# A change to a kernel

A Trainium2 kernel in raw Bass. Each change is traced through the code before it is run; then its result is given, and at the end why.

## The inputs

The reference program's inputs, by name, type and shape:

~~~text
L0_attn_hidden_states: float32 [2, 512, 256]
L0_attn_W_qkvz: float32 [256, 12288]
L0_attn_W_ba: float32 [256, 64]
L0_attn_conv_weight: float32 [8192, 4]
L0_attn_A_log: float32 [32]
L0_attn_dt_bias: float32 [32]
L0_attn_norm_weight: float32 [128]
L0_attn_W_out: float32 [4096, 256]
L0_ffn_router_w: float32 [256, 8]
L0_ffn_w_gate: float32 [8, 256, 128]
L0_ffn_w_up: float32 [8, 256, 128]
L0_ffn_w_down: float32 [8, 128, 256]
L0_ffn_sw_gate: float32 [256, 256]
L0_ffn_sw_up: float32 [256, 256]
L0_ffn_sw_down: float32 [256, 256]
~~~

## The kernel

This version passes the check below. Parts that the changes do not touch are left out, as marked.

~~~python
from contextlib import ExitStack
import concourse.bass as bass
from concourse import mybir
F32 = mybir.dt.float32
ALU = mybir.AluOpType
ACT = mybir.ActivationFunctionType
AX = mybir.AxisListType
P = 128
NK, R, D = 16, 2, 128
NV = NK * R
B, S, H = 2, 512, 256
UNITS = B * S // P
CH = S // P
KT = H // P
M = UNITS * R
HW = 2 * D + 2 * R * D
TAPS = 4
# ... lines 18 to 37 stand in the diff
        for kind in ("state", "solve", "local", "update"):
            if (kind == "state" and c == 0) or (kind == "update" and c == CH - 1):
                continue
            for b in range(B):
                job[kind, b * CH + c] = k
                k += 1
    assert k == OUTPUT
    return job
# ... lines 46 to 59 left out
    def did(self, ins):
        ins.then_inc(self.sem, 1)
        self.k += 1
        return self.k
    def wait(self, k=None):
        self.eng.wait_ge(self.sem, self.base + (self.k if k is None else k))
def build(nc, x_in, w_qkvz, w_ba, conv_w, a_log, dt_bias, norm_w, w_out, router_w, w_gate, w_up, w_down,
          sw_gate, sw_up, sw_down, out, decay_rows, raw_blocks, inv_blocks):
    xf = x_in.rearrange("b (c p) h -> p (b c) h", p=P)
    of = out.rearrange("b (c p) h -> p (b c) h", p=P)
    with ExitStack() as ctx:
        def sb(name, shape):
            return ctx.enter_context(nc.sbuf_tensor(name, shape, F32))
        def sem(name):
            return ctx.enter_context(nc.semaphore(name))
        bank = [ctx.enter_context(nc.psum_tensor(f"bank{i}", [P, 512], F32)) for i in range(8)]
        ring_a, ring_b = bank[:4], bank[4:]
        ident = sb("ident", [P, P])
# ... lines 78 to 82 left out
        minus_half = sb("minus_half", [P, M])
# ... lines 84 to 86 left out
        acc = sb("acc", [P, UNITS, H])
        xnT = sb("xnT", [P, KT, UNITS * P])
# ... lines 89 to 110 left out
        khat, kqT, attn = ([t[:, i] for i in range(2)] for t in (khat2, kqT2, attn2))
        v = sb("v", [P, M, D])
        gz = sb("gz", [P, M, D])
        dec2 = sb("dec2", [P, 2, M, P])
        dec, decn = dec2[:, 0], dec2[:, 1]
        nmat = sb("nmat", [P, M, P])
        n16 = sb("n16", [P, M, P])
# ... lines 118 to 122 left out
        UT0 = sb("UT0", [P, 2, M, P])
        U0, T0 = UT0[:, 0], UT0[:, 1]
        Xm = sb("Xm", [P, M, P])
        U1 = sb("U1", [P, M, P])
        T1 = sb("T1", [P, M, P])
        U2 = U1
        st = sb("st", [P, B, R * D])
        w_ = sb("w_", [P, B, R, D])
        vn = sb("vn", [P, B, R, D])
        vd = sb("vd", [P, B, R, D])
# ... lines 133 to 158 stand in the diff
            "filled_a", "filled_b", "pro_filled", "pro_dve", "pro_act", "pro_pool", "gates_ready",
            "taps_qk_ready", "taps_v_ready", "sc_a_ready", "sc_b_ready", "tap_done", "tanh_done", "act_done", "sq_done", "ss_done", "rr_done",
# ... lines 161 to 168 stand in the diff
        def filled_a(eng, h, kind, i):
            eng.wait_ge(s["filled_a"], h * JOBS_A + job_a(h, kind, i) + 2)
        def drained_from_a(eng, h, kind, i):
            eng.wait_ge(drained_a[i], h * (JOBS_A // 4) + job_a(h, kind, i) // 4 + 2)
        def free_a(eng, h, kind, i):
            eng.wait_ge(drained_a[i], h * (JOBS_A // 4) + job_a(h, kind, i) // 4 + 1)
        def filled_b(eng, n, j):
            eng.wait_ge(s["filled_b"], n * JOBS_B + j + 2)
# ... lines 177 to 183 left out
        def _(sp):
            sp.dma_start(X, xf).then_inc(s["x_loaded"], 16)
            sp.dma_start(U1[:, 0, :].rearrange("p (k c) -> p k c", k=KT), w_ba.rearrange("(k p) c -> p k c", p=P)
                         ).then_inc(s["params_loaded"], 16)
            sp.dma_start(U1[:, 1, 0:NV], a_log.rearrange("(a h) -> a h", a=1).to_broadcast([P, NV])
                         ).then_inc(s["params_loaded"], 16)
            sp.dma_start(U1[:, 1, NV:2 * NV], dt_bias.rearrange("(a h) -> a h", a=1).to_broadcast([P, NV])
                         ).then_inc(s["params_loaded"], 16)
            sp.dma_start(T1[0:64, 0:TAPS, :].rearrange("t a p -> t (a p)"),
                         conv_w.rearrange("(t p) a -> t (p a)", p=P)).then_inc(s["params_loaded"], 16)
            sp.dma_start(normw[:], norm_w.rearrange("(p a) -> p a", a=1)).then_inc(s["params_loaded"], 16)
            sp.wait_ge(s["gates_ready"], 1)
            sp.dma_start(decay_rows, Xm[0:NV, 0:UNITS, :].rearrange("h u i -> h (u i)")
                         ).then_inc(s["rows_stored"], 16)
            sp.wait_ge(s["rows_stored"], 16)
            def columns(h, at, width):
                return w_qkvz[:, bass.ds(h * HW + at, width)].rearrange("(k p) c -> p k c", p=P)
            def load_qk(h, first=False):
                if not first:
                    filled_a(sp, h - 1, QKJ, 3)
                sp.dma_start(Wqk[:], columns(h, 0, 2 * D)).then_inc(s["wqk_loaded"], 16)
            def load_v(h, first=False):
                if not first:
                    filled_a(sp, h - 1, VJ, 3)
                sp.dma_start(Wv[:], columns(h, 2 * D, R * D)).then_inc(s["wv_loaded"], 16)
            def load_z(h):
                filled_b(sp, h - 1, OUTJ[3])
                sp.dma_start(Wz[:], columns(h, 2 * D + R * D, R * D)).then_inc(s["wz_loaded"], 16)
                sp.dma_start(Wo[:], w_out[bass.ds(h * R * D, R * D), :].rearrange("(r p) c -> p r c", p=P)
                             ).then_inc(s["wo_loaded"], 16)
            def load_rows(h, first=False):
                if not first:
                    for g in range(4):
                        drained_from_a(sp, h - 1, GRAM, g)
                for r in range(R):
                    sp.dma_start(dec.rearrange("p (u r) i -> p u r i", r=R)[:, :, r, :],
                                 decay_rows[bass.ds(h * R + r, 1), :].rearrange("h (u i) -> h u i", u=UNITS)
                                 .to_broadcast([P, UNITS, P])).then_inc(s["rows_loaded"], 16)
            def blocks_out(h):
                sp.wait_ge(s["nmat_done"], (h + 1) * 4)
                for k in range(NB):
                    sp.dma_start(raw_blocks[k].rearrange("m j i -> j m i"),
                                 nmat[k * BLK:(k + 1) * BLK, :, k * BLK:(k + 1) * BLK]
                                 ).then_inc(s["raw_stored"], 16)
                sp.wait_ge(s["raw_stored"], (h + 1) * 16 * NB)
                sp.dma_start(nblk[:], raw_blocks.rearrange("k m j i -> (k m) j i")).then_inc(s["raw_loaded"], 16)
            def blocks_back(h):
                sp.wait_ge(s["base_done"], (h + 1) * 2)
                sp.dma_start(inv_blocks[1].rearrange("k m c i -> (k m) c i"), tblk[:]).then_inc(s["inv_stored"], 16)
                sp.dma_start(inv_blocks[0].rearrange("k m c i -> (k m) c i"), ublk[:]).then_inc(s["inv_stored"], 16)
                sp.wait_ge(s["inv_stored"], (h + 1) * 32)
                for i, dst, said in ((1, T0, "t0_loaded"), (0, U0, "u0_loaded")):
                    for k in range(NB):
                        sp.dma_start(dst[k * BLK:(k + 1) * BLK, :, k * BLK:(k + 1) * BLK],
# ... lines 238 to 254 left out
            blocks_out(0)
            load_rows(1)
            blocks_back(0)
            with sp.Fori(0, (NK - 2) // 2) as pair:
                for parity in range(2):
                    body(pair * 2 + parity, True, True)
            body(NK - 2, True, False)
# ... lines 262 to 294 stand in the diff
            st_ = Steps(po, s["pro_pool"])
            st_.did(po.memset(ident[:], 0.0))
            st_.did(po.memset(ones[:], 1.0))
            st_.did(po.memset(merge16[:], 0.0))
            st_.did(po.memset(merge32[:], 0.0))
            st_.did(po.memset(minus_half[:], -0.5))
            st_.wait()
            st_.did(po.affine_select(out=ident[:], in_=ident[:], compare_op=ALU.not_equal, fill=1.0, base=0,
                                     pattern=[[-1, P]], channel_multiplier=1))
            st_.did(po.affine_select(out=upper[:], in_=ones[:], compare_op=ALU.is_ge, fill=0.0, base=0,
                                     pattern=[[1, P]], channel_multiplier=-1))
            st_.wait()
            st_.did(po.tensor_scalar(below[:], upper[:], -MASKED, MASKED, ALU.mult, ALU.add))
            for m_, size in ((merge16, 16), (merge32, 32)):
                half = m_[:].rearrange("p (b h l) -> p b h l", h=2, l=size)[:, :, 1, :]
                nb = P // (2 * size)
                st_.did(po.memset(half, 1.0))
                st_.wait()
                st_.did(po.affine_select(out=half, in_=half, compare_op=ALU.is_ge, fill=0.0, base=0,
                                         pattern=[[-2 * size, nb], [0, size]], channel_multiplier=1))
                st_.wait()
                st_.did(po.affine_select(out=half, in_=half, compare_op=ALU.is_ge, fill=0.0, base=size - 1,
                                         pattern=[[2 * size, nb], [0, size]], channel_multiplier=-1))
            for e in range(E):
                st_.did(po.memset(rank_w[:, e:e + 1], float(E - e)))
            st_.did(po.memset(U0, 0.0))
            st_.did(po.memset(T0, 0.0))
            st_.did(po.memset(ublk[:], 0.0))
            st_.did(po.memset(acc[:], 0.0))
            for t, value in ((l2_consts[:, 0, 0:UNITS], D), (l2_consts[:, 0, UNITS:M], 1.0),
                             (l2_consts[:, 1, 0:UNITS], 4 * D * L2_EPS), (l2_consts[:, 1, UNITS:M], 4 * L2_EPS),
                             (rms_consts[:, 0], 1.0 / D), (rms_consts[:, 1], 4 * RMS_EPS)):
                st_.did(po.memset(t, float(value)))
            st_.wait()
# ... lines 329 to 337 stand in the diff
                po.tensor_copy(dst[:], scal[:, :, :, bass.ds(h * R, R)]).then_inc(s[said], 1)
            def head_taps_qk(h):
                po.tensor_copy(taps_qk[:, :, 0], convT[:, :, bass.ds(h, 1)].rearrange("p t a -> p (t a)"))
                po.tensor_copy(taps_qk[:, :, 1], convT[:, :, bass.ds(h + NK, 1)].rearrange("p t a -> p (t a)")
                               ).then_inc(s["taps_qk_ready"], 1)
            def head_taps_v(h):
                po.tensor_copy(taps_v[:], convT[:, :, bass.ds(h * R + 2 * NK, R)]).then_inc(s["taps_v_ready"], 1)
            def mask_rows(h):
                po.wait_ge(s["rows_loaded"], (h + 1) * 16 * R)
                po.tensor_tensor(dec, dec, below[:].unsqueeze(1).to_broadcast([P, M, P]), ALU.add
                                 ).then_inc(s["masked"], 1)
            def decays_n(h, n=None):
                po.wait_ge(s["exp_done"], h + 1)
                if n is not None:
                    filled_b(po, n, MERGE + 15)
                po.wait_ge(s["sc_a_ready"], h + 1)
                po.tensor_tensor(decn, dec,
                                 sc_a[:, S_NBETA].rearrange("p u r -> p (u r)").unsqueeze(2).to_broadcast([P, M, P]),
                                 ALU.mult).then_inc(s["decn_done"], 1)
            def qk_rsqrt(h):
                ps = Steps(po, s["rr_step"], h * RR_STEPS)
                po.wait_ge(s["ss_done"], h * 4 + 5)
                ps.did(po.tensor_tensor(rr[:], ss[:], l2_consts[:, 0], ALU.mult))
                ps.wait()
                ps.did(po.tensor_tensor(rr[:], rr[:], l2_consts[:, 1], ALU.add))
                ps.wait()
                po.tensor_tensor(rr[:], rr[:], minus_half[:], ALU.pow).then_inc(s["rr_done"], 1)
            def half_of(t, half):
                return t.rearrange("p (b c x) -> p b c x", b=2, c=2)[:, :, half, :]
            def out_rsqrt(n, half):
                ps = Steps(po, s["rr_out_step"], n * 2 * RR_STEPS + half * RR_STEPS)
                dst = half_of(rr_out[:], half)
                po.wait_ge(s["ss2_done"], n * 4 + 2 * half + 3)
                ps.did(po.tensor_tensor(dst, half_of(ss_out[:], half), half_of(rms_consts[:, 0], half), ALU.mult))
# ... lines 372 to 374 left out
                po.tensor_tensor(dst, dst, half_of(minus_half[:], half), ALU.pow).then_inc(s["rr2_done"], 1)
            def n_parts(h, dst, mask):
                for g in range(4):
                    ms = slice(4 * g, 4 * g + 4)
                    po.tensor_tensor(dst[:, ms], nmat[:, ms], mask[:].unsqueeze(1).to_broadcast([P, 4, P]),
                                     ALU.mult).then_inc(s["n_ready"], 1)
            def gate(n, half):
                for b_ in range(B):
                    drained_from_b(po, n, RJ["local", b_ * CH + 2 * half + 1])
                for k in (2 * half, 2 * half + 1):
# ... lines 385 to 387 left out
                    po.tensor_tensor(core[:, ms], core[:, ms], gz[:, ms], ALU.mult).then_inc(s["x_gated"], 1)
            def scale_out(n, half):
                po.wait_ge(s["rr2_done"], n * 2 + half + 1)
                for k in (2 * half, 2 * half + 1):
                    ms = slice(4 * GROUPS[k], 4 * GROUPS[k] + 4)
                    po.tensor_tensor(core[:, ms], core[:, ms], rr_out[:, ms].unsqueeze(2).to_broadcast([P, 4, D]),
                                     ALU.mult).then_inc(s["x_scaled"], 1)
            def body(n, more, most):
# ... lines 396 to 409 left out
                gate(n, 1)
# ... lines 411 to 434 left out
            n_parts(0, n16, merge16)
            n_parts(0, n32, merge32)
            head_scalars(1, sc_a, "sc_a_ready")
            mask_rows(1)
            with po.Fori(0, (NK - 2) // 2) as pair:
                for parity in range(2):
                    body(pair * 2 + parity, True, True)
            body(NK - 2, True, False)
            body(NK - 1, False, False)
# ... lines 444 to 456 stand in the diff
            for q in range(4):
                k, hf = q // 2, q % 2
                for i in range(4):
                    mm = pe.transpose(bank[q][:, i * P:(i + 1) * P], lin_x()[:, hf * 4 + i, k * P:(k + 1) * P],
                                      ident[:])
                mm.then_inc(s["pro_filled"], 1)
            pe.wait_ge(s["params_loaded"], 80)
            for a in range(TAPS):
                mm = pe.transpose(bank[5][:, a * 64:(a + 1) * 64],
                                  T1[0:64, 0:TAPS, :].rearrange("t a p -> t (a p)")[:, a:TAPS * P:TAPS],
                                  ident[0:64, 0:64])
            mm.then_inc(s["pro_filled"], 1)
            pe.wait_ge(s["pro_dve"], PRO_NORM + 5)
            wba = U1[:, 0, :].rearrange("p (k c) -> p k c", k=KT)
            for u in range(UNITS):
                for k in range(KT):
                    mm = pe.matmul(bank[4][:, u * 64:(u + 1) * 64], xnT[:, k, u * P:(u + 1) * P], wba[:, k, :],
                                   start=(k == 0), stop=(k == KT - 1))
            mm.then_inc(s["pro_filled"], 1)
            pe.wait_ge(s["pro_dve"], PRO_G)
            g_ = U1[:, 2:4, :].rearrange("p a b -> p (a b)")
            pe.matmul(bank[6][:, 0:256], upper[:], g_, start=True, stop=True)
            pe.matmul(bank[6][:, 256:512], ones[:], g_, start=True, stop=True).then_inc(s["pro_filled"], 1)
            for u in range(UNITS):
                mm = pe.matmul(bank[u // 4][0:NV, (u % 4) * P:(u % 4 + 1) * P], g_[:, u * NV:(u + 1) * NV], upper[:],
                               start=True, stop=True)
            mm.then_inc(s["pro_filled"], 1)
            pe.wait_ge(s["pro_dve"], PRO_DVE)
            pe.wait_ge(s["pro_act"], PRO_ACT)
            def merge_step(n, step, g):
# ... lines 487 to 511 left out
                mm.then_inc(s["filled_b"], 1)
# ... lines 513 to 534 left out
            def by_token(h, job, first):
                for i in range(4):
                    free_a(pe, h, job, i)
                    pe.wait_ge(s["act_done"], h * 8 + first + i + 2)
# ... lines 539 to 542 left out
            def back(h, parity):
                for g in range(4):
# ... lines 545 to 548 left out
                    for i in range(2):
                        for x_, src in enumerate((khat[parity], qhat)):
                            c0 = (2 * i + x_) * P
# ... lines 552 to 561 left out
            def recur(n, c, parity, between):
                for b in range(B):
                    u = b * CH + c
                    if c:
# ... lines 566 to 569 left out
                        pe.matmul(ring_b[j % 4][:, 256:512], kqT[parity][:, u, 1, :], st[:, b], start=True, stop=True
                                  ).then_inc(s["filled_b"], 1)
                for b in range(B):
# ... lines 573 to 575 left out
                    if c:
                        pe.wait_ge(s["w_done"], n * (UNITS - B) + (c - 1) * B + b + 1)
# ... lines 578 to 584 left out
                    mm.then_inc(s["filled_b"], 1)
                if between:
                    between[0]()
                for b in range(B):
# ... lines 589 to 595 left out
                    mm.then_inc(s["filled_b"], 1)
                for b in range(B):
                    u = b * CH + c
                    if c < CH - 1:
                        j = RJ["update", u]
                        free_b(pe, n, j)
                        pe.wait_ge(s["vd_done"], n * (UNITS - B) + c * B + b + 1)
                        pe.matmul(ring_b[j % 4][:, 0:256], khat[parity][:, u], vd[:, b].rearrange("p r d -> p (r d)"),
                                  start=True, stop=True).then_inc(s["filled_b"], 1)
                if len(between) > 1:
                    between[1]()
            def output(n):
                for half in range(2):
                    for k in (2 * half, 2 * half + 1):
# ... lines 610 to 614 left out
                        mm.then_inc(s["filled_b"], 1)
                    if half == 0:
                        pe.wait_ge(s["wo_loaded"], (n + 1) * 16)
                    for k in (2 * half, 2 * half + 1):
# ... lines 619 to 625 left out
                        mm.then_inc(s["filled_b"], 1)
# ... lines 627 to 662 left out
            with pe.Fori(0, (NK - 2) // 2) as pair:
                for parity in range(2):
                    body(pair * 2 + parity, parity, True, True)
            body(NK - 2, 0, True, False)
            body(NK - 1, 1, False, False)
            pe.wait_ge(s["ep_dve"], EP_XN2)
            for q in range(4):
                k, hf = q // 2, q % 2
                for i in range(4):
                    mm = pe.transpose(bank[q][:, i * P:(i + 1) * P], lin_x()[:, hf * 4 + i, k * P:(k + 1) * P],
# ... lines 673 to 714 stand in the diff
            a.wait_ge(s["pro_filled"], 6)
            pa.did(a.activation(beta, b3[:, :, 0:2], ACT.Exp, scale=-1.0))
            pa.did(a.activation(U1[:, 1, 0:NV], U1[:, 1, 0:NV], ACT.Exp))
            a.wait_ge(s["pro_dve"], PRO_ABS)
            e_ = T1[:, 8:10, :]
            pa.did(a.activation(e_, e_, ACT.Exp, scale=-1.0))
            pa.wait()
            pa.did(a.activation(e_, e_, ACT.Ln, bias=1.0))
            a.wait_ge(s["pro_filled"], 8)
            a.wait_ge(s["pro_dve"], PRO_G + 2)
# ... lines 725 to 727 left out
            a.wait_ge(s["pro_dve"], PRO_DVE)
            def tap(h, j):
# ... lines 730 to 734 left out
                a.activation(y[:, j], ring_a[j % 4][:], ACT.Copy, scale=tap_of(TAPS - 1, j)
                             ).then_inc(s["tap_done"], 1)
            def half_tanh(h, j):
                drained_from_a(a, h, QKJ if j < 4 else VJ, j % 4)
                a.wait_ge(s["act_done"], h * 8 + (j - 1 if j > 1 else 0) + 1)
                a.activation(th[:, j % 2], y[:, j], ACT.Tanh, scale=0.5).then_inc(s["tanh_done"], 1)
            def z_tanh(h, g, more):
# ... lines 742 to 744 left out
                else:
                    a.wait_ge(s["act_done"], (h + (1 if more else 0)) * 8 + 9)
                a.activation(th[:, g % 2], ring_a[g][:], ACT.Tanh, scale=0.5).then_inc(s["z_tanh"], 1)
            def squares(h):
                for i in range(4):
                    filled_a(a, h, TR_QK, i)
                    a.wait_ge(s["ss_done"], h * 4 + (i - 1 if i > 1 else 0) + 1)
# ... lines 752 to 770 left out
            def merge(n, step):
                for g in range(4):
# ... lines 773 to 776 left out
                    dst, src = {0: (Xm[:, ms], whole), 3: (Xm[:, ms], whole), 2: (T1[:, ms], whole),
# ... lines 778 to 780 left out
                    a.activation(dst, src, ACT.Copy).then_inc(drained_b[g], 1)
            def recur(n, c):
                for b in range(B):
                    u = b * CH + c
                    if c:
                        j = RJ["state", u]
                        a.wait_ge(s["w_done"], n * (UNITS - B) + (c - 1) * B + b + 1)
# ... lines 788 to 793 left out
                for b in range(B):
# ... lines 795 to 798 left out
                    if c < CH - 1:
                        a.wait_ge(s["vd_done"], n * (UNITS - B) + c * B + b + 1)
# ... lines 801 to 804 left out
                    for r in range(R):
                        t = a.activation(vn[:, b, r], ring_b[j % 4][:, r * D:(r + 1) * D], ACT.Copy,
                                         scale=sc_b[:, S_BETA, u, r:r + 1])
                    t.then_inc(drained_b[j % 4], 1)
            def out_squares(n, k):
                g = GROUPS[k]
                a.wait_ge(s["x_gated"], n * 4 + k + 1)
                a.wait_ge(s["ss2_done"], n * 4 + (k - 1 if k > 1 else 0) + 1)
# ... lines 813 to 815 left out
            def out_by_channel(n, half):
                for k in (2 * half, 2 * half + 1):
                    g = GROUPS[k]
                    filled_b(a, n, XTJ[k])
                    a.activation(xT[:, 4 * g:4 * g + 4].rearrange("p m d -> p (m d)"), ring_b[XTJ[k] % 4][:],
                                 ACT.Copy, scale=normw[:, 0:1]).then_inc(drained_b[XTJ[k] % 4], 1)
# ... lines 822 to 884 left out
            v_by_token(0)
            decays(1)
            with a.Fori(0, (NK - 2) // 2) as pair:
                for parity in range(2):
                    body(pair * 2 + parity, parity, True, True)
            body(NK - 2, 0, True, False)
            body(NK - 1, 1, False, False)
# ... lines 892 to 912 stand in the diff
                d.sem_inc(q)
            pr = Steps(d, s["pro_dve"])
            flat8 = lin_x()
# ... lines 916 to 922 stand in the diff
            d.wait_ge(s["pro_filled"], 5)
            pr.did(d.tensor_copy(convT[:].rearrange("p a t -> p (a t)"), bank[5][:, 0:256]))
            d.wait_ge(s["pro_filled"], 6)
            d.wait_ge(s["pro_act"], 2)
            za = T1[:, 6:8, :]
            za4 = za.rearrange("p a b -> p (a b)").rearrange("p (u k r) -> p u k r", u=UNITS, r=R)
            ain = bank[4][:].rearrange("p (u k x) -> p u k x", u=UNITS, x=4)[:, :, :, 2:4]
            dtb = U1[:, 1, NV:2 * NV].rearrange("p (k r) -> p k r", r=R).unsqueeze(1).to_broadcast([P, UNITS, NK, R])
            pr.did(d.tensor_tensor(za4, ain, dtb, ALU.add))
            pr.wait()
            e_ = T1[:, 8:10, :]
            pr.did(d.scalar_tensor_tensor(e_, za, -1.0, za, ALU.mult, ALU.max))
            d.wait_ge(s["pro_act"], 4)
            pr.did(d.scalar_tensor_tensor(za, za, 0.0, e_, ALU.max, ALU.add))
            beta = scal[:, S_BETA]
            pr.did(d.tensor_scalar(beta, beta, 1.0, None, ALU.add))
            pr.wait()
            pr.did(d.reciprocal(beta, beta))
            g_ = U1[:, 2:4, :].rearrange("p a b -> p (a b)").rearrange("p (u h) -> p u h", u=UNITS)
            pr.did(d.scalar_tensor_tensor(g_, za.rearrange("p a b -> p (a b)").rearrange("p (u h) -> p u h", u=UNITS),
                                          -1.0, U1[:, 1, 0:NV].unsqueeze(1).to_broadcast([P, UNITS, NV]),
                                          ALU.mult, ALU.mult))
            assert pr.k == PRO_G
            d.wait_ge(s["pro_filled"], 8)
            G = scal[:, S_G].rearrange("p u h -> p (u h)")
            pr.did(d.tensor_copy(G, bank[6][:, 0:256]))
            pr.wait()
            gl = T1[:, 10:14, :].rearrange("p a b -> p (a b)")
            d.tensor_copy(gl[:, 0:256], bank[6][:, 256:512])
            pr.did(d.tensor_tensor(gl[:, 256:512], bank[6][:, 256:512], G, ALU.subtract))
            d.tensor_copy(Xm[0:NV, 0:4, :].rearrange("h u i -> h (u i)"), bank[0][0:NV, :])
            d.tensor_copy(Xm[0:NV, 4:8, :].rearrange("h u i -> h (u i)"), bank[1][0:NV, :]
                          ).then_inc(s["gates_ready"], 1)
            d.wait_ge(s["pro_act"], 6)
            pr.did(d.tensor_copy(scal[:, S_EGL].rearrange("p u h -> p (u h)"), gl[:, 0:256]))
# ... lines 958 to 963 left out
            def conv(h, j):
                d.wait_ge(s["tap_done"], h * 8 + j + 1)
                ds = Steps(d, s["conv_step"], h * CONV_STEPS + 2 * j)
                for back in range(1, TAPS):
                    if back > 1:
                        ds.wait()
# ... lines 970 to 975 left out
            def silu(h, j):
                d.wait_ge(s["tanh_done"], h * 8 + j + 1)
                d.scalar_tensor_tensor(y[:, j], th[:, j % 2], 1.0, y[:, j], ALU.add, ALU.mult
                                       ).then_inc(s["act_done"], 1)
            def z_gate(h, g):
                d.wait_ge(s["z_tanh"], h * 4 + g + 1)
                d.scalar_tensor_tensor(gz[:, 4 * g:4 * g + 4].rearrange("p m d -> p (m d)"), th[:, g % 2], 1.0,
                                       ring_a[g][:], ALU.add, ALU.mult).then_inc(drained_a[g], 1)
            def square_sums(h):
                for i in range(4):
                    d.wait_ge(s["sq_done"], h * 4 + i + 1)
                    d.tensor_reduce(ss[:, 4 * i:4 * i + 4], sq[:, i % 2].rearrange("p (u d) -> p u d", d=D), AX.X,
                                    ALU.add).then_inc(s["ss_done"], 1)
            def normalise(h, parity):
                d.wait_ge(s["rr_done"], h + 1)
                for i in range(4):
                    dst = (qhat, khat[parity])[i // 2]
# ... lines 993 to 996 left out
            def n_of(h):
                d.wait_ge(s["decn_done"], h + 1)
                for g in range(4):
                    filled_a(d, h, GRAM, g)
                    times_decays(g, nmat, decn, 0).then_inc(s["nmat_done"], 1)
            def a_of(h, parity):
                for g in range(4):
                    times_decays(g, attn[parity], dec, 1).then_inc(drained_a[g], 1)
# ... lines 1005 to 1011 left out
            def invert_blocks(h, lo=1, hi=BLK):
                ds = Steps(d, s["base_step"], h * BASE_STEPS + (2 * lo - 3 if lo > 1 else 0))
                if lo == 1:
                    d.wait_ge(s["raw_loaded"], (h + 1) * 16)
                else:
                    ds.wait()
                for i in range(lo, hi):
                    if i == 1:
                        ds.did(d.tensor_copy(ublk[:, 0:1, 1], nblk[:, 0:1, 1]))
                        ds.wait()
# ... lines 1022 to 1025 left out
                    ds.wait()
                    t = d.tensor_reduce(ublk[:, 0:i, i], pv, AX.X, ALU.add)
                    if i < BLK - 1:
                        ds.did(t)
                        if i < hi - 1:
                            ds.wait()
# ... lines 1032 to 1037 left out
            def merge(n, step):
                for g in range(4):
                    ms = slice(4 * g, 4 * g + 4)
                    filled_b(d, n, MERGE + 4 * step + g)
                    d.tensor_tensor(U1[:, ms], ring_b[g][:].rearrange("p (m i) -> p m i", m=4),
                                    (U0 if step == 1 else U1)[:, ms], ALU.add).then_inc(drained_b[g], 1)
# ... lines 1044 to 1094 left out
            def out_sums(n, k):
                g = GROUPS[k]
                d.wait_ge(s["sq2_done"], n * 4 + k + 1)
                d.tensor_reduce(ss_out[:, 4 * g:4 * g + 4],
                                sq[:, k % 2].rearrange("p (m d) -> p m d", d=D), AX.X,
                                ALU.add).then_inc(s["ss2_done"], 1)
            def accumulate(n, half):
                for k in (2 * half, 2 * half + 1):
# ... lines 1103 to 1105 left out
                    d.tensor_tensor(au, au, ring_b[OUTJ[k] % 4][:], ALU.add).then_inc(drained_b[OUTJ[k] % 4], 1)
# ... lines 1107 to 1171 left out
            with d.Fori(0, (NK - 2) // 2) as pair:
                for parity in range(2):
                    body(pair * 2 + parity, parity, True, True)
            body(NK - 2, 0, True, False)
            body(NK - 1, 1, False, False)
            ep = Steps(d, s["ep_dve"])
            for g in range(4):
                d.wait_ge(drained_b[g], NK * (JOBS_B // 4) + 1)
            t = d.tensor_copy(comb[:, :, E:FT], ones[:, 0:UNITS * 2].rearrange("p (u e) -> p u e", e=2))
            t.then_inc(s["ep_drained"], 1)
            d.wait_ge(s["ep_drained"], 1)
            def pool_turn(k):
                def wait():
# ... lines 1185 to 1196 stand in the diff
                ep.did(d.tensor_copy(xnT[:, q // 2, (q % 2) * 512:(q % 2 + 1) * 512], bank[q][:]))
            d.wait_ge(s["ep_pe"], 5)
            lg = bank[4][:, 0:UNITS * E].rearrange("p (u e) -> p u e", e=E)
            def row(i):
                return best[:, i].unsqueeze(2).to_broadcast([P, UNITS, E])
            ep.did(d.tensor_reduce(best[:, 0], lg, AX.X, ALU.max))
            ep.wait()
            ep.did(d.tensor_tensor(logits, lg, row(0), ALU.subtract))
            assert ep.k == EP_EXP, ep.k
            d.wait_ge(s["ep_act"], 1)
            ep.did(d.tensor_reduce(best[:, 1], probs, AX.X, ALU.add))
            ep.wait()
            ep.did(d.reciprocal(best[:, 1], best[:, 1]))
            ep.wait()
            ep.did(d.tensor_tensor(probs, probs, row(1), ALU.mult))
            ep.wait()
            src = probs
            for i, pick in enumerate((first, second)):
                ep.did(d.tensor_reduce(best[:, i], src, AX.X, ALU.max))
                ep.wait()
                ep.did(d.tensor_tensor(pick, src, row(i), ALU.is_equal))
                ep.wait()
                ep.did(d.tensor_tensor(pick, pick, rank_w[:].unsqueeze(1).to_broadcast([P, UNITS, E]), ALU.mult))
                ep.wait()
                ep.did(d.tensor_reduce(best[:, 2], pick, AX.X, ALU.max))
# ... lines 1222 to 1224 left out
                if i == 0:
                    src = logits
                    ep.did(d.scalar_tensor_tensor(logits, first, -2.0, probs, ALU.mult, ALU.add))
                    ep.wait()
            ep.did(d.tensor_tensor(best[:, 3], best[:, 0], best[:, 1], ALU.add))
            ep.wait()
            ep.did(d.reciprocal(best[:, 3], best[:, 3]))
            ep.did(d.tensor_tensor(first, first, row(0), ALU.mult))
            ep.did(d.tensor_tensor(second, second, row(1), ALU.mult))
            ep.wait()
            ep.did(d.tensor_tensor(first, first, second, ALU.add))
            ep.wait()
            ep.did(d.tensor_tensor(comb[:, :, 0:E], first, row(3), ALU.mult))
            ep.wait()
# ... lines 1239 to 1268 stand in the diff
_INS = ["L0_attn_hidden_states", "L0_attn_W_qkvz", "L0_attn_W_ba", "L0_attn_conv_weight", "L0_attn_A_log",
        "L0_attn_dt_bias", "L0_attn_norm_weight", "L0_attn_W_out", "L0_ffn_router_w", "L0_ffn_w_gate",
        "L0_ffn_w_up", "L0_ffn_w_down", "L0_ffn_sw_gate", "L0_ffn_sw_up", "L0_ffn_sw_down"]
def kernel(**inputs):
    import numpy as np
    import concourse.bacc as bacc
    from concourse.bass_utils import run_bass_kernel_spmd
    nc = bacc.Bacc("TRN2", target_bir_lowering=False, num_devices=1)
    arrays, args = {}, []
    for name in _INS:
        a = np.ascontiguousarray(inputs[name])
        arrays[name + "_dram"] = a
        args.append(nc.dram_tensor(name + "_dram", a.shape, mybir.dt.from_np(a.dtype), kind="ExternalInput").ap())
    args.append(nc.dram_tensor("out_dram", (B, S, H), F32, kind="ExternalOutput").ap())
    args.append(nc.dram_tensor("decay_rows", (NV, UNITS * P), F32, kind="Internal").ap())
    args.append(nc.dram_tensor("raw_blocks", (NB, M, BLK, BLK), F32, kind="Internal").ap())
    args.append(nc.dram_tensor("inv_blocks", (2, NB, M, BLK, BLK), F32, kind="Internal").ap())
# ... lines 1286 to 1288 left out
~~~

## The check

Each version is built for the chip and then run in the instruction-level simulator with its race detector on. The run must end, and the outputs must be finite and agree with the reference within bounds. A version can fail by a data race, a semaphore race, a deadlock, NaN or inf, wrong values, a read of memory that it has not written, or a refusal by the build. The simulator fills memory that was never written with NaN and refuses most reads of bytes that still belong to an earlier tile.

## Change 1, to the kernel above

~~~diff
--- before.py
+++ after.py
@@ -18,20 +18,17 @@
 BLK = 16
 NB = P // BLK
 E, FH, FS = 8, 128, 256
-FW = E * FH + FS
-FT = FW // P
+FT = E + FS // P
 LN_EPS, RMS_EPS, L2_EPS = 1e-5, 1e-6, 1e-6
 QKJ, VJ, TR_QK, BACK, GRAM, TR_V, ZJ, JOBS_A = 0, 8, 12, 16, 20, 32, 52, 28
 MERGE, RECUR, OUTPUT, JOBS_B = 0, 32, 60, 68
 S_G, S_NEG, S_EG, S_EGL, S_BETA, S_BK, S_NBETA, NSC = 0, 1, 2, 3, 4, 5, 6, 7
-FCHUNKS = ((0, 512), (512, 512), (1024, 256))
-PRO_NORM, PRO_ABS, PRO_G, PRO_DVE = 5, 13, 17, 22
+PRO_NORM, PRO_ABS, PRO_G, PRO_DVE = 2, 10, 14, 19
 PRO_POOL, PRO_ACT = 5 + 3 + 6 + E + 5 + 6, 6
 CONV_STEPS, BASE_STEPS, RR_STEPS = 2 * 8, 2 * BLK - 4, 2
 GROUPS = (0, 2, 1, 3)
 MASKED = -1e30
-EP_NORMS, EP_XN2, EP_EXP, EP_COMB = (5, 12, 45), 13, 19, 40
-EP_LOADS = 16 * (8 + 2 + 1)
+EP_NORMS, EP_XN2, EP_EXP, EP_COMB = (2, 6, 36), 7, 13, 34
 def recurrence_jobs():
     job, k = {}, RECUR
     for c in range(CH):
@@ -133,26 +130,25 @@
         qs = sb("qs", [P, B, R, D])
         core = Xm
         xT = T1
-        lin = gz
-        mean = sb("mean", [P, UNITS])
+        stats = sb("stats", [P, UNITS, 6])
+        moments = sb("moments", [P, UNITS, 2])
         rstd = sb("rstd", [P, UNITS])
-        FG = y[:].rearrange("p a b -> p (a b)")[:, 0:KT * FW].rearrange("p (k c) -> p k c", k=KT)
-        FU = UT0[:].rearrange("p a b c -> p (a b c)")[:, 0:KT * FW].rearrange("p (k c) -> p k c", k=KT)
-        FD = dec2[:].rearrange("p a b c -> p (a b c)")[:, 0:FT * H].rearrange("p (t h) -> p t h", t=FT)
+        fw = [y[:].rearrange("p a b -> p (a b)")[:, i * 3 * H:(i + 1) * 3 * H] for i in range(2)]
+        w_gate_of, w_up_of = ([t[:, i * H:(i + 1) * H].rearrange("p (k c) -> p k c", k=KT) for t in fw]
+                              for i in range(2))
+        w_down_of = [t[:, 2 * H:3 * H] for t in fw]
+        hT = [UT0[:, i].rearrange("p m i -> p (m i)")[:, 0:UNITS * P] for i in range(2)]
+        thf = n16[:].rearrange("p a b -> p (a b)")[:, 0:2 * S].rearrange("p (b i) -> p b i", b=B)
         X = attn2[:, 1].rearrange("p m i -> p (m i)").rearrange("p (u h) -> p u h", u=UNITS)
         router = sb("router", [P, KT, E])
         def lin_x():
             return v[:].rearrange("p a b -> p (a b)").rearrange("p (u h) -> p u h", u=UNITS)
-        xt = kqT[0][:, 0]
-        hid = nmat[:].rearrange("p a b -> p (a b)")[:, 0:FW]
-        thf = n16[:].rearrange("p a b -> p (a b)")[:, 0:FW]
-        hT = attn[0][:, 0:FT]
-        best = sb("best", [P, 4, UNITS])
-        rest = y[:].rearrange("p a b -> p (a b)")[:, KT * FW:]
+        rest = y[:].rearrange("p a b -> p (a b)")[:, 6 * H:]
         logits, probs, first, second = (rest[:, i * UNITS * E:(i + 1) * UNITS * E]
                                         .rearrange("p (u e) -> p u e", u=UNITS) for i in range(4))
         comb = rest[:, 4 * UNITS * E:4 * UNITS * E + UNITS * FT].rearrange("p (u e) -> p u e", u=UNITS)
-        comb_u = sb("comb_u", [P, FT])
+        comb_e = sb("comb_e", [P, UNITS])
+        best = sb("best", [P, 4, UNITS])
         s = {n: sem(n) for n in (
             "x_loaded", "params_loaded", "rows_stored", "wqk_loaded", "wv_loaded", "wz_loaded", "rows_loaded", "wo_loaded",
             "raw_stored", "raw_loaded", "inv_stored", "t0_loaded", "u0_loaded",
@@ -161,8 +157,8 @@
             "z_tanh", "masked", "exp_done", "decn_done", "nmat_done", "n_ready", "base_done",
             "w_done", "vd_done", "x_gated", "sq2_done", "ss2_done", "rr2_done", "x_scaled",
             "conv_step", "base_step", "rr_step", "rr_out_step",
-            "ep_dve", "ep_act", "ep_pool", "ep_pe", "ep_w_loaded", "ep_drained", "out_stored",
-            "f_xt", "f_gu", "f_tanh", "f_h", "f_hs", "f_tr", "f_hT", "f_down", "f_y", "f_gated", "comb_ready", "layer_done")}
+            "ep_dve", "ep_act", "ep_pool", "ep_pe", "router_loaded", "ep_drained", "out_stored",
+            "f_w_loaded", "f_gu", "f_tanh", "f_gated", "f_h", "f_down", "f_y", "comb_ready", "acc_cleared", "layer_done")}
         drained_a = [sem(f"drained_a{i}") for i in range(4)]
         drained_b = [sem(f"drained_b{i}") for i in range(4)]
         blk = ctx.enter_context(nc.Block())
@@ -262,33 +258,47 @@
             body(NK - 1, False, False)
             filled_b(sp, NK - 1, RJ["local", UNITS - 1])
             sp.dma_start(X, xf).then_inc(s["x_loaded"], 16)
-            for t, we, ws in ((FG, w_gate, sw_gate), (FU, w_up, sw_up)):
-                for k in range(KT):
-                    sp.dma_start(t[:, k, 0:E * FH].rearrange("p (e h) -> p e h", e=E),
-                                 we[:, k * P:(k + 1) * P, :].rearrange("e p h -> p e h")
-                                 ).then_inc(s["ep_w_loaded"], 16)
-                    sp.dma_start(t[:, k, E * FH:FW], ws[k * P:(k + 1) * P, :]).then_inc(s["ep_w_loaded"], 16)
-            sp.dma_start(FD[:, 0:E, :], w_down.rearrange("e p d -> p e d")).then_inc(s["ep_w_loaded"], 16)
-            sp.dma_start(FD[:, E:FT, :], sw_down.rearrange("(t p) d -> p t d", p=P)).then_inc(s["ep_w_loaded"], 16)
             sp.dma_start(router[:],
-                         router_w.rearrange("(k p) e -> p k e", p=P)).then_inc(s["ep_w_loaded"], 16)
+                         router_w.rearrange("(k p) e -> p k e", p=P)).then_inc(s["router_loaded"], 16)
+            def load_tile(i, gate, up, down):
+                for dst, src in ((w_gate_of[i], gate), (w_up_of[i], up), (w_down_of[i], down)):
+                    sp.dma_start(dst, src).then_inc(s["f_w_loaded"], 16)
+            def load_expert(e, i):
+                load_tile(i, w_gate[bass.ds(e, 1)].rearrange("a (k p) h -> p (a k) h", p=P),
+                          w_up[bass.ds(e, 1)].rearrange("a (k p) h -> p (a k) h", p=P),
+                          w_down[bass.ds(e, 1)].rearrange("a p d -> p (a d)"))
+            load_expert(0, 0)
+            load_expert(1, 1)
+            with sp.Fori(1, E // 2) as pair:
+                for i in range(2):
+                    sp.wait_ge(s["f_down"], pair * 8 + (4 * i - 4))
+                    load_expert(pair * 2 + i, i)
+            for i in range(2):
+                sp.wait_ge(s["f_down"], 4 * (E + i - 1))
+                cs = slice(i * P, (i + 1) * P)
+                load_tile(i, sw_gate[:, cs].rearrange("(k p) h -> p k h", p=P),
+                          sw_up[:, cs].rearrange("(k p) h -> p k h", p=P), sw_down[cs, :])
             sp.wait_ge(s["layer_done"], 1)
             sp.dma_start(of, X).then_inc(s["out_stored"], 16)
             sp.wait_ge(s["out_stored"], 16)
-        def norm(dve, act_sq, steps, src, dst, pool_wait):
-            steps.did(dve.tensor_reduce(mean[:], src, AX.X, ALU.add))
+        def norm(dve, steps, src, dst, pool_wait):
+            for u in range(UNITS):
+                t = dve.bn_stats(stats[:, u], src[:, u])
+            steps.did(t)
             steps.wait()
-            steps.did(dve.tensor_scalar(mean[:], mean[:], 1.0 / H, None, ALU.mult))
+            for u in range(UNITS):
+                t = dve.bn_aggr(moments[:, u], stats[:, u])
+            k = steps.did(t)
+            pool_wait()
+            for u in range(UNITS):
+                t = dve.tensor_scalar(dst[:, u], src[:, u], moments[:, u, 0:1], rstd[:, u:u + 1],
+                                      ALU.subtract, ALU.mult)
+            steps.did(t)
+            return k
+        def rstd_of(po, steps):
+            steps.did(po.tensor_scalar(rstd[:], moments[:, :, 1], 1.0, LN_EPS, ALU.mult, ALU.add))
             steps.wait()
-            steps.did(dve.tensor_tensor(dst, src, mean[:].unsqueeze(2).to_broadcast([P, UNITS, H]), ALU.subtract))
-            steps.wait()
-            flat = lin[:].rearrange("p a b -> p (a b)").rearrange("p (u h) -> p u h", u=UNITS)
-            steps.did(dve.tensor_tensor(flat, dst, dst, ALU.mult))
-            steps.wait()
-            k = steps.did(dve.tensor_reduce(rstd[:], flat, AX.X, ALU.add))
-            pool_wait()
-            steps.did(dve.tensor_tensor(dst, dst, rstd[:].unsqueeze(2).to_broadcast([P, UNITS, H]), ALU.mult))
-            return k
+            steps.did(po.tensor_tensor(rstd[:], rstd[:], minus_half[:, 0:UNITS], ALU.pow))
         @blk.gpsimd
         def _(po):
             po.sem_inc(s["n_ready"])
@@ -329,9 +339,7 @@
             st_.did(po.memset(ublk[:].rearrange("p a b -> p (a b)")[:, 0:BLK * BLK:BLK + 1], 1.0))
             assert st_.k == PRO_POOL, st_.k
             po.wait_ge(s["pro_dve"], PRO_NORM)
-            st_.did(po.tensor_scalar(rstd[:], rstd[:], 1.0 / H, LN_EPS, ALU.mult, ALU.add))
-            st_.wait()
-            st_.did(po.tensor_tensor(rstd[:], rstd[:], minus_half[:, 0:UNITS], ALU.pow))
+            rstd_of(po, st_)
             po.wait_ge(s["pro_dve"], PRO_DVE)
             po.wait_ge(s["pro_act"], PRO_ACT)
             def head_scalars(h, dst, said):
@@ -444,13 +452,10 @@
             ep = Steps(po, s["ep_pool"])
             for done in EP_NORMS:
                 po.wait_ge(s["ep_dve"], done)
-                ep.did(po.tensor_scalar(rstd[:], rstd[:], 1.0 / H, LN_EPS, ALU.mult, ALU.add))
-                ep.wait()
-                ep.did(po.tensor_tensor(rstd[:], rstd[:], minus_half[:, 0:UNITS], ALU.pow))
+                rstd_of(po, ep)
         @blk.tensor
         def _(pe):
-            for name in ("filled_b", "f_gu", "f_tr", "f_down"):
-                pe.sem_inc(s[name])
+            pe.sem_inc(s["filled_b"])
             pe.sem_inc(s["filled_a"], 1 + job_a(0, QKJ, 0))
             pe.wait_ge(s["pro_pool"], PRO_POOL)
             pe.wait_ge(s["pro_dve"], PRO_NORM + 1)
@@ -673,42 +678,42 @@
                                       ident[:])
                 mm.then_inc(s["ep_pe"], 1)
             pe.wait_ge(s["ep_dve"], EP_XN2 + 4)
-            pe.wait_ge(s["ep_w_loaded"], EP_LOADS)
+            pe.wait_ge(s["router_loaded"], 16)
             for u in range(UNITS):
                 for k in range(KT):
                     mm = pe.matmul(bank[4][:, u * E:(u + 1) * E], xnT[:, k, u * P:(u + 1) * P],
                                    router[:, k, :], start=(k == 0), stop=(k == KT - 1))
             mm.then_inc(s["ep_pe"], 1)
             pe.wait_ge(s["ep_dve"], EP_COMB)
-            with pe.Fori(0, UNITS) as u:
-                pe.wait_ge(s["f_xt"], u + 1)
-                for q, (c0, cw) in enumerate(FCHUNKS):
-                    if q == 2:
-                        pe.wait_ge(s["f_h"], u * 3 + 2)
-                    elif q == 0:
-                        pe.wait_ge(s["f_h"], u * 3 + 1)
-                    else:
-                        pe.wait_ge(s["f_h"], u * 3 + 1)
-                    for x_, wt in enumerate((FG, FU)):
+            def gate_up(e, i):
+                pe.wait_ge(s["f_w_loaded"], e * 48 + 48)
+                for b in range(B):
+                    pe.wait_ge(s["f_h"], e * 2 + b + 1)
+                    for x_, w in enumerate((w_gate_of[i], w_up_of[i])):
                         for k in range(KT):
-                            mm = pe.matmul(bank[2 * (q % 2) + x_][:, 0:cw], xt[:, k, :], wt[:, k, c0:c0 + cw],
+                            mm = pe.matmul(bank[2 * b + x_][:], w[:, k], xnT[:, k, b * S:(b + 1) * S],
                                            start=(k == 0), stop=(k == KT - 1))
                     mm.then_inc(s["f_gu"], 1)
-                for q, (c0, cw) in enumerate(FCHUNKS):
-                    pe.wait_ge(s["f_hs"], u * 3 + q + 2)
-                    pe.wait_ge(s["f_hT"], u * 3 + (1 if q == 2 else 0) + 1)
-                    for i in range(cw // P):
-                        mm = pe.transpose(bank[4 + q % 2][:, i * P:(i + 1) * P], hid[:, c0 + i * P:c0 + (i + 1) * P],
-                                          ident[:])
-                    mm.then_inc(s["f_tr"], 1)
-                pe.wait_ge(s["f_hT"], u * 3 + 4)
-                pe.wait_ge(s["f_y"], u + 1)
-                for i in range(FT):
-                    mm = pe.matmul(bank[6][:, 0:H], hT[:, i], FD[:, i], start=(i == 0), stop=(i == FT - 1))
-                mm.then_inc(s["f_down"], 1)
+            def down(e, i):
+                for g in range(4):
+                    pe.wait_ge(s["f_h"], e * 2 + g // 2 + 3)
+                    pe.wait_ge(s["f_y"], e * 4 + g + 1)
+                    for x_ in range(2):
+                        u = 2 * g + x_
+                        mm = pe.matmul(bank[4 + g][:, x_ * H:(x_ + 1) * H], hT[i][:, u * P:(u + 1) * P],
+                                       w_down_of[i], start=True, stop=True)
+                    mm.then_inc(s["f_down"], 1)
+            gate_up(0, 0)
+            with pe.Fori(0, (FT - 2) // 2) as pair:
+                gate_up(pair * 2 + 1, 1)
+                down(pair * 2, 0)
+                gate_up(pair * 2 + 2, 0)
+                down(pair * 2 + 1, 1)
+            gate_up(FT - 1, 1)
+            down(FT - 2, 0)
+            down(FT - 1, 1)
         @blk.scalar
         def _(a):
-            a.sem_inc(s["f_hT"])
             pa = Steps(a, s["pro_act"])
             b3 = bank[4][:].rearrange("p (h x) -> p h x", x=4)
             beta = scal[:, S_BETA].rearrange("p u (k r) -> p (u k) r", r=R)
@@ -892,21 +897,16 @@
             ea = Steps(a, s["ep_act"])
             a.wait_ge(s["ep_dve"], EP_EXP)
             ea.did(a.activation(probs, logits, ACT.Exp))
-            with a.Fori(0, UNITS) as u:
-                for q, (c0, cw) in enumerate(FCHUNKS):
-                    a.wait_ge(s["f_gu"], u * 3 + q + 2)
-                    a.wait_ge(s["f_h"], u * 3 + 1)
-                    a.activation(thf[:, c0:c0 + cw], bank[2 * (q % 2)][:, 0:cw], ACT.Tanh, scale=0.5
-                                 ).then_inc(s["f_tanh"], 1)
-                for q, (c0, cw) in enumerate(FCHUNKS):
-                    a.wait_ge(s["f_tr"], u * 3 + q + 2)
-                    a.wait_ge(s["f_down"], u + 1)
-                    a.activation(hT[:, c0 // P:(c0 + cw) // P].rearrange("p a b -> p (a b)"), bank[4 + q % 2][:, 0:cw],
-                                 ACT.Copy).then_inc(s["f_hT"], 1)
+            with a.Fori(0, FT) as e:
+                for b in range(B):
+                    a.wait_ge(s["f_gu"], e * 2 + b + 1)
+                    a.activation(thf[:, b], bank[2 * b][:], ACT.Tanh, scale=0.5).then_inc(s["f_tanh"], 1)
         @blk.vector
         def _(d):
-            for name in ("act_done", "ss_done", "ss2_done", "f_h", "f_hs", "f_y"):
+            for name in ("act_done", "ss_done", "ss2_done"):
                 d.sem_inc(s[name])
+            d.sem_inc(s["f_h"], 2)
+            d.sem_inc(s["f_y"], 4)
             for q in drained_a:
                 d.sem_inc(q, 1 + job_a(0, QKJ, 0) // 4)
             for q in drained_b:
@@ -916,7 +916,7 @@
             def pool_first():
                 d.wait_ge(s["pro_pool"], PRO_POOL + 2)
             d.wait_ge(s["x_loaded"], 16)
-            norm(d, None, pr, X, flat8, pool_first)
+            norm(d, pr, X, flat8, pool_first)
             for q in range(4):
                 d.wait_ge(s["pro_filled"], q + 1)
                 pr.did(d.tensor_copy(xnT[:, q // 2, (q % 2) * 512:(q % 2 + 1) * 512], bank[q][:]))
@@ -1185,12 +1185,13 @@
                     d.wait_ge(s["ep_pool"], 2 * k)
                 return wait
             norms = []
-            norms.append(norm(d, None, ep, acc[:], acc[:], pool_turn(1)))
+            norms.append(norm(d, ep, acc[:], acc[:], pool_turn(1)))
             ep.wait()
             d.wait_ge(s["x_loaded"], 32)
             ep.did(d.tensor_tensor(X, X, acc[:], ALU.add))
             ep.wait()
-            norms.append(norm(d, None, ep, X, lin_x(), pool_turn(2)))
+            d.memset(acc[:], 0.0).then_inc(s["acc_cleared"], 1)
+            norms.append(norm(d, ep, X, lin_x(), pool_turn(2)))
             assert ep.k == EP_XN2, ep.k
             for q in range(4):
                 d.wait_ge(s["ep_pe"], q + 1)
@@ -1239,30 +1240,39 @@
             ep.did(d.tensor_scalar(comb, comb, 0.5, None, ALU.mult))
             ep.wait()
             assert ep.k == EP_COMB, ep.k
-            with d.Fori(0, UNITS) as u:
-                d.wait_ge(s["f_gu"], u * 3 + 1)
-                d.wait_ge(s["f_hs"], u * 3 + 1)
-                d.tensor_copy(comb_u[:], comb[:, bass.ds(u, 1), :].rearrange("p a e -> p (a e)")).then_inc(s["comb_ready"], 1)
-                d.tensor_copy(xt, xnT[:, :, bass.ds(u * P, P)]).then_inc(s["f_xt"], 1)
-                for q, (c0, cw) in enumerate(FCHUNKS):
-                    d.wait_ge(s["f_tanh"], u * 3 + q + 1)
-                    d.wait_ge(s["f_tr"], u * 3 + 1)
-                    hq = hid[:, c0:c0 + cw]
-                    d.scalar_tensor_tensor(hq, thf[:, c0:c0 + cw], 1.0, bank[2 * (q % 2)][:, 0:cw], ALU.add, ALU.mult
+            d.wait_ge(s["acc_cleared"], 1)
+            def hidden(e, i):
+                for b in range(B):
+                    h_ = hT[i][:, b * S:(b + 1) * S]
+                    d.wait_ge(s["f_tanh"], e * 2 + b + 1)
+                    d.scalar_tensor_tensor(h_, thf[:, b], 1.0, bank[2 * b][:], ALU.add, ALU.mult
                                            ).then_inc(s["f_gated"], 1)
-                    d.wait_ge(s["f_gated"], u * 3 + q + 1)
-                    d.tensor_tensor(hq, hq, bank[2 * (q % 2) + 1][:, 0:cw], ALU.mult).then_inc(s["f_h"], 1)
-                    d.wait_ge(s["f_h"], u * 3 + q + 2)
-                    if q == 0:
-                        d.wait_ge(s["comb_ready"], u + 1)
-                    h3 = hq.rearrange("p (e h) -> p e h", h=P)
-                    d.tensor_tensor(h3, h3, comb_u[:, c0 // P:(c0 + cw) // P].unsqueeze(2).to_broadcast([P, cw // P, P]),
-                                    ALU.mult).then_inc(s["f_hs"], 1)
-                d.wait_ge(s["f_down"], u + 2)
-                d.tensor_copy(acc[:, bass.ds(u, 1), :].rearrange("p a h -> p (a h)"), bank[6][:, 0:H]
-                              ).then_inc(s["f_y"], 1)
-            d.wait_ge(s["f_y"], UNITS + 1)
-            norms.append(norm(d, None, ep, acc[:], acc[:], pool_turn(3)))
+                    d.wait_ge(s["f_gated"], e * 2 + b + 1)
+                    d.tensor_tensor(h_, h_, bank[2 * b + 1][:], ALU.mult).then_inc(s["f_h"], 1)
+            def weigh(e):
+                d.tensor_copy(comb_e[:], comb[:, :, bass.ds(e, 1)].rearrange("p u a -> p (u a)")
+                              ).then_inc(s["comb_ready"], 1)
+                for g in range(4):
+                    if g == 0:
+                        d.wait_ge(s["comb_ready"], e + 1)
+                    d.wait_ge(s["f_down"], e * 4 + g + 1)
+                    d.wait_ge(s["f_y"], e * 4 + g + 1)
+                    for x_ in range(2):
+                        u = 2 * g + x_
+                        t = d.scalar_tensor_tensor(acc[:, u], bank[4 + g][:, x_ * H:(x_ + 1) * H],
+                                                   comb_e[:, u:u + 1], acc[:, u], ALU.mult, ALU.add)
+                    t.then_inc(s["f_y"], 1)
+            hidden(0, 0)
+            with d.Fori(0, (FT - 2) // 2) as pair:
+                hidden(pair * 2 + 1, 1)
+                weigh(pair * 2)
+                hidden(pair * 2 + 2, 0)
+                weigh(pair * 2 + 1)
+            hidden(FT - 1, 1)
+            weigh(FT - 2)
+            weigh(FT - 1)
+            d.wait_ge(s["f_y"], 4 * FT + 4)
+            norms.append(norm(d, ep, acc[:], acc[:], pool_turn(3)))
             ep.wait()
             d.tensor_tensor(X, X, acc[:], ALU.add).then_inc(s["layer_done"], 1)
             assert tuple(norms) == EP_NORMS, norms
~~~

### Trace

1. The diff in its order.
   - Constants: `FT = E + FS // P` = 10; `PRO_*` each fall by 3; `EP_NORMS`, `EP_XN2`, `EP_EXP`, `EP_COMB` are re-counted.
   - Buffers: `fw[0..1]` are two weight tiles in `y`; `hT[0..1]` lie in `UT0`; `thf` is in `n16`; `rest` moves to `y` column 1536. `stats`, `moments` and `comb_e` are new.
   - Semaphores: `router_loaded`, `f_w_loaded` and `acc_cleared` are new.
   - SP: streams weights per expert into two tiles.
   - `norm`: uses `bn_stats`/`bn_aggr`; Pool gets `rstd_of`.
   - PE: `gate_up` in banks 0-3, `down` in banks 4-7.
   - ACT: one loop over `FT`.
   - DVE: new pre-increments, `acc` cleared, `hidden` and `weigh`.

2. Norm counts. `norm` adds one step after `bn_stats`, one after `bn_aggr` and one after the scaling.
   - Prologue: k = 2 = `PRO_NORM`, and the final step is 3 = `PRO_NORM + 1`, which PE waits for.
   - Epilogue: norm 1 gives 2 and 3, the `X` add gives 4, norm 2 gives 6 and 7 = `EP_XN2`, four copies give 11, max and subtract give 13 = `EP_EXP`.
   - The old distance from `EP_EXP` to `EP_COMB` was 21, and 13 + 21 = 34. The third norm reaches 36.

   All three match `EP_NORMS = (2, 6, 36)`.

3. Norm data. Is `moments` read before it is complete? Pool waits for step 2, attached to the eighth `bn_aggr`; VectorE is a strict FIFO by the Trainium skill. DVE then waits through `pool_wait()` for both Pool steps before reading `rstd`. Pool rewrites `rstd` for norm 2 only at `ep_dve` 6, past step 3 of norm 1's reads. The operands are SBUF fp32 on VectorE and GpSimd. Closed.

4. `acc`. `d.memset(acc[:], 0.0)` follows `ep.wait()` on the `X` add, its last reader. `d.wait_ge(s["acc_cleared"], 1)` stands before the first `weigh`. No accumulation reads stale norm data.

5. Aliases. The tiles take columns 0 to 1535 of `y`. `rest` starts at 1536 and needs 256 + 80 columns; the old code needed 2560 plus the same. `UT0` halves hold M*P = 2048 columns against 1024 used, and `n16` holds 2048 against 1024. DMA into `y` starts after the same SP wait as the old `FG` load. `hT` is written far later, after `EP_COMB`. The tiles never overlap `probs` or `comb`.

6. Gate/up handshake. `f_h` starts at 2.
   - e=0: PE waits 1 and 2, which pass at once.
   - e=1, b=0: waits 3, the end of `hidden(0)` for b=0, so banks 0 and 1 are free.
   - e=9, b=1: waits 20, the end of `hidden(8)` for b=1.
   - ACT waits `f_gu` e*2+b+1, raised by the last matmul of both banks; DVE waits `f_tanh` with the same count.

   Could ACT overwrite `thf[:, b]` still being read? Its `f_gu` follows PE's `f_h` wait, which follows the reader. ACT and DVE never use the same bank unordered.

7. Down handshake. `f_y` starts at 4.
   - `down(0)`: waits 1 to 4 and `f_h` 3 or 4.
   - `down(1)`, g=0: waits 5, after `weigh(0)` g=0, so bank 4 is free.
   - `down(9)`, g=3: waits 40; the final DVE wait is 44 = 4 + 40.

   `hidden(2, 0)` rewrites `hT[0]`, but its `f_tanh` depends on `gate_up(2)`, which PE issues after `down(0)`; matmuls complete in program order by the TensorE page. Progress: the order gate_up(1), down(0), gate_up(2) matches DVE's hidden(1), weigh(0), hidden(2). No cycle appears.

8. Weight slot reuse. For pair=1, i=0, SP waits `f_down` 4, the end of `down(0)`, then loads expert 2. For i=1 it waits 8; at pair=3, i=1 it waits 24; the shared halves wait 28 and 32. Each is the end of the tile's previous user, whose `gate_up` came earlier on PE. No weight tile is overwritten while read.

9. `comb_e`. Is it overwritten while `weigh(8)` still reads it? Between earlier trips a `hidden` intervenes. At the end `weigh(FT - 2)` is followed directly by `weigh(FT - 1)`, whose copy has no wait on `f_y` first. Only same-engine order protects this write after read. The Trainium skill measures stale same-engine reads after writes, and shows no failing write after read. This is a weak possibility only.

10. Weight arrival counts. SP executes `load_expert(0, 0)` and then `load_expert(1, 1)` with no wait between. Each issues three DMAs with `.then_inc(s["f_w_loaded"], 16)`, so six increments of 16 are outstanding on one semaphore, total 96. PE's first wait, in `gate_up(0, 0)`, is `pe.wait_ge(s["f_w_loaded"], e * 48 + 48)` = 48. Which three DMAs meet it? The DMA page says completion is not FIFO per issuing engine and warns that with two DMAs in flight on one semaphore, later engine completions can fill the earlier wait. Thus the 48 may contain parts of expert 1's increments while a piece of `w_gate_of[0]` is missing.

11. Does any other wait order expert 1's loads after that count? SP has none before `pair` = 1. PE's wait on `router_loaded` covers one different DMA, and `EP_COMB` descends from DVE, which does not wait for `f_w_loaded`. The long norm and routing chain makes the data likely to be there in time, but it orders neither load with the wait. Elsewhere the printed waits for a several-DMA batch take its whole total: `params_loaded` 80, `raw_stored` times `NB`, and the removed `EP_LOADS`. Here 48 is a partial total.

12. Later trips. The load of expert 2 starts after `down(0)`, which follows PE's wait for 96 in `gate_up(1, 1)`. Expert 3 starts after `down(1)`, following the wait for 144. So only the first pair is exposed.

13. Forecast. The handshakes and counts hold. The partial wait for 48 on `f_w_loaded`, reachable by increments of either of two unordered loads, is structural on every schedule and met first; it should be reported as a semaphore race. The `comb_e` rewrite is a lesser doubt, and a pass would need same-queue DMA increments to be taken as ordered.

Verdict before the run: it fails with a semaphore race (chance of passing: 17 in 100).

### Result

The version failed with a semaphore race.

~~~text
SemaphoreRace: PE (I-3131) waits for semaphore $155 f_w_loaded >= 48, which can be met by SP (I-365) (incremented it to 16), SP (I-366) (incremented it to 32), SP (I-367) (incremented it to 48) and also by SP (I-368) (incremented it to 64), SP (I-369) (incremented it to 80), SP (I-370) (incremented it to 96): on hardware the wait may pass after either.
~~~

## Trying a fix

Step 10 found it: PE's wait for 48 on `f_w_loaded` can be met by I-365 to I-367 of `load_expert(0, 0)` or by I-368 to I-370 of `load_expert(1, 1)`. The second batch must start after the first has landed; a wait on SP supplies that for this exposed pair.

~~~diff
--- before.py
+++ after.py
@@ -269,4 +269,5 @@
                           w_down[bass.ds(e, 1)].rearrange("a p d -> p (a d)"))
             load_expert(0, 0)
+            sp.wait_ge(s["f_w_loaded"], 48)
             load_expert(1, 1)
             with sp.Fori(1, E // 2) as pair:
~~~

The three later DMAs now follow the full 48, so neither wait for 48 can count them. Expert 2's loads follow PE's wait for 96, and each later load likewise follows the wait before it. SP's new wait depends only on DMAs already issued, so it cannot deadlock. The remaining risk is a fault hidden behind this one, such as the rewrite of `comb_e` in `weigh(FT - 1)`, protected only by VectorE's order. A pass is more likely. Chance of passing: 82 in 100.

The patched version failed with a data race.

~~~text
RaceCondition: Single-core race (core 0)
WRITE(comb_e) without proper synchronization with prior op READ(comb_e) which is DVE instruction #2509, but this WRITE is only synchronized with DVE instructions through #2508.
Prior Instruction I-6453 : DVE TensorScalarPtr wait:S[f_y]>=33 out=[dt.float32@acc_set:[[2048, 128], [1, 256]]] in=[dt.float32@bank4_set:[[512, 128], [1, 256]], dt.float32@comb_e_set:[[8, 128], [1, 1]], dt.float32@acc_set:[[2048, 128], [1, 256]]] op0=AluOpType.mult reverse0=False op1=AluOpType.add reverse1=False apply_transpose=False is_tensor_scalar_addr=False is_scalar_tensor_tensor=True is_tensor_tensor_scan=False negate_second_output=False 
Current Instruction I-6467 : DVE TensorCopy out=[dt.float32@comb_e_set:[[8, 128], [1, 8]]] in=[dt.float32@y_set+1801:[[4096, 128], [10, 8]]]  update:S[comb_ready]++1
~~~

### A second try, on top of the first

The first fault is gone, and another that it hid now shows, the one step 9 doubted. I-6453 waits for `f_y` >= 33, which is `e * 4 + g + 1` at e = 8, g = 0, and reads `comb_e`. I-6467 reads column 1536 + 256 + 9 = 1801 of `y`, so it is the copy of `weigh(FT - 1)`, and rewrites `comb_e`. DVE is synchronized only through #2508 at that copy, while the read is #2509. In the earlier calls a `hidden` with its wait on `f_gated` lies between; change 1 put `weigh(FT - 1)` directly behind `weigh(FT - 2)`. The copy needs a wait for every earlier read of `comb_e`. With `f_y` started at 4, those reads bring it to `e * 4 + 4`. Placed at the head of `weigh`, this guards every call.

~~~diff
--- before.py
+++ after.py
@@ -1252,4 +1252,5 @@
                     d.tensor_tensor(h_, h_, bank[2 * b + 1][:], ALU.mult).then_inc(s["f_h"], 1)
             def weigh(e):
+                d.wait_ge(s["f_y"], e * 4 + 4)
                 d.tensor_copy(comb_e[:], comb[:, :, bass.ds(e, 1)].rearrange("p u a -> p (u a)")
                               ).then_inc(s["comb_ready"], 1)
~~~

At e = 0 the pre-increment of 4 meets the wait. At e = 9 it needs 40 = 4 + 36, the increments of the nine earlier calls, all issued before it on DVE, so it cannot deadlock. Each increment sits on the second instruction of its pair, whose completion also covers the first on the in-order engine. No later increment can precede the wait. What remains is a third fault hidden so far, in the final norm for instance, which seems less likely. Chance of passing: 90 in 100.

The patched version passed the check.

The pass confirms both waits together. The first alone left the race on `comb_e`, the second was not tried alone, and the patched version was not run on a chip. They cure both faults that the check reported; no run shows whether a chip would give wrong values from the second. The first orders more than needed: "must start after the first has landed" is too strong, since one semaphore per tile would also do. It gives up the overlap of the first two experts' loads. In `weigh`, the inner wait on `f_y` now adds nothing, since `e * 4 + g + 1` never exceeds `e * 4 + 4`.

## Why change 1 failed

The deciding rule for the first fault is the one that step 10 takes from the DMA page. Before the change, PE's only wait on `ep_w_loaded` took the whole `EP_LOADS`, so no partial count could be met by the wrong DMAs.

The second fault falls under the check's rule that a VectorE write must be synchronized with every earlier instruction's read of the same bytes, also one on the same engine. Issue order on DVE alone does not satisfy it. The old loop met it: before the copy into `comb_u`, `d.wait_ge(s["f_hs"], u * 3 + 1)` waited for all scalings of the previous trip.

On a chip a wait of 48 could pass with part of expert 0's weights missing; the page reports stale data from this pattern on trn2. The long routing chain before PE's wait makes that unlikely here, but does not order it (not run).

The trace in hindsight. The forecast named the first fault rightly; steps 10 and 11 decided it. Step 9 described the second correctly but called it "a weak possibility only", and step 13 "a lesser doubt"; the check reported it once the first was gone. Step 12 holds: in the patched version, one SP wait between the first two loads was enough for that semaphore.

Step 8's counts hold: `pair * 8 + (4 * i - 4)` gives 24 at pair=3, i=1, and `4 * (E + i - 1)` gives 28 and 32. Step 1 is too wide in one point: of the `PRO_*` constants, `PRO_POOL` and `PRO_ACT` do not change; the other four fall by 3.

To carry over. When a change streams tiles by DMA through two slots, add up all increments that can be outstanding on the semaphore at each wait; a wait for part of that total needs one semaphore per slot, or a wait between the loads. Check each reused buffer also where the loop is unrolled at its end, since the wait that separated a read from the next write may be missing there.
